# A change to a kernel

A Trainium2 kernel in raw Bass. Each change is traced through the code before it is run; then its result is given, and at the end why.

## The inputs

From the reference program:

~~~python
kernel_name = 'mk_decoder_postln_d1_seqx_r8_0944d7'
~~~

The reference program's inputs, by name, type and shape:

~~~text
x: float32 [4, 256, 256]
ctx_1024: float32 [4, 256, 128]
L0_attn_wq: float32 [256, 256]
L0_attn_bq: float32 [256]
L0_attn_wk: float32 [256, 256]
L0_attn_bk: float32 [256]
L0_attn_wv: float32 [256, 256]
L0_attn_bv: float32 [256]
L0_attn_wg: float32 [256, 256]
L0_attn_bg: float32 [256]
L0_attn_wo: float32 [256, 256]
L0_attn_bo: float32 [256]
L0_attn_gn_w: float32 [256]
L0_attn_gn_b: float32 [256]
L0_attn_gamma: float32 [16]
L0_xattn_in_proj_w: float32 [256, 128]
L0_xattn_conv_w: float32 [256, 4]
L0_xattn_conv_b: float32 [256]
L0_xattn_x_proj_w: float32 [40, 256]
L0_xattn_dt_proj_w: float32 [256, 8]
L0_xattn_dt_proj_b: float32 [256]
L0_xattn_A_log: float32 [256, 16]
L0_xattn_D: float32 [256]
L0_ffn_Wg: float32 [8, 256]
L0_ffn_W1: float32 [896, 256]
L0_ffn_W2: float32 [256, 896]
L0_ffn_W3: float32 [896, 256]
L0_ffn_A1: float32 [8, 32, 256]
L0_ffn_B1: float32 [8, 896, 32]
L0_ffn_A2: float32 [8, 32, 896]
L0_ffn_B2: float32 [8, 256, 32]
L0_ffn_A3: float32 [8, 32, 256]
L0_ffn_B3: float32 [8, 896, 32]
~~~

## The kernel

This version passes the check below. Parts that the changes do not touch are left out, as marked.

~~~python
import concourse.bass as bass
from concourse import mybir
from contextlib import ExitStack
B, S, H = 4, 256, 256
P = 128
NT, NH2 = S // P, H // P
HEADS, DH = 16, 16
GH = P // DH
DI, DS, DR, DC = 256, 16, 8, 4
E, R, F = 8, 32, 896
FM = F // P
EPS = 1e-5
NR = 2 * E + 2
UN = 2
UNITS = 2 * DS // UN
RING = 4
# ... lines 17 to 19 left out
for _n, _w in (("bq", 2), ("bk", 2), ("bg", 2), ("gnw", 2), ("gnb", 2), ("cw", 2 * DC), ("cb", 2),
               ("dtb", 2), ("D", 2), ("alog", 2 * DS)):
# ... lines 22 to 28 left out
    _at += _w
NFFW = _at
SPLIT = ("W1", "W3", "B1", "B3")
BLOCK = F // 2
BLOCKS = len(SPLIT) * 2 * F // BLOCK
PER_W = 2 * F // BLOCK
FF_PIECES = [("W1",), ("W3",), ("B3",), ("A1", "A3"), ("A2",), ("W2",), ("B2",)]
# ... lines 36 to 42 stand in the diff
    r1_ready=7, r1_pow=1, r1_shift=1, r2_shift=1, x1_ready=2, z_tanh=1, r2_ready=9, r2_pow=1, x2_ready=2, x2T_ready=2,
    lg_ready=1, lg_exp=1, rt_step=19,
    xf_filled=14, a_filled=2, rtT_ready=1, mk_ready=2, rw_ready=1, keep_ready=1, mk1_ready=1,
    xl_ready=1, am_ready=4, amh_ready=4, aml_ready=2, aml_pool=2,
    th_ready=14, s_ready=14, q3_ready=14, xs_ready=7, xsum_ready=7, xs_used=14,
    a2_ready=3, down_done=1, r3_ready=8, r3_pow=1, y_shift=1, y_ready=2,
# ... lines 49 to 59 stand in the diff
    uses = []
    for i in range(SLOTS):
        s, r = turn(i)
        if i == 11:
            uses += [("X2", 0)]
        if s < B and r % 2 == 0:
            uses += [("SC", PAIRS * s + 2 * r + w) for w in range(4)]
        if r == 0:
            uses += [("KN", s)] if s < B else []
            uses += [("GATE", s - 1)] if s <= B else []
            uses += [("OUT", s - 2)] if s > 1 else []
        if r == 1:
            uses += [("V", s)] if s < B else []
            uses += [("MEAN", s - 1)] if s <= B else []
        if r == 2:
            uses += [("VAR", s - 1)] if 0 < s <= B else []
            uses += [("Q", s + 1)] if 0 < s < B - 1 else []
        if r == 3:
            uses += [("KV", s)] if s < B else []
            uses += [("K", s + 1)] if s + 1 < B else []
        uses += {9: [("Z", 0)], 11: [("LG", 0), ("IN", 1)], 12: [("A1", 0), ("A3", 0)],
                 13: [("RT", 0), ("DBL", 1), ("MK", 0), ("MD", 0)], 15: [("DT", 1), ("RW", 0)]}.get(i, [])
    return uses
ROTATED = gen_order()
STAGED = [("OUT", B - 1)]
for _b in range(1, B):
    _n = [_b + 1] if _b + 1 < B else []
    STAGED += [("Z", _b)] + [("IN", n) for n in _n] + [("X2", _b), ("LG", _b)] + [("DBL", n) for n in _n] + [("A1", _b), ("RT", _b)]
    STAGED += [("DT", n) for n in _n] + [(name, _b) for name in ("MK", "MD", "A3", "RW")]
GEN = [(name, b) for name, b, _ in PRELUDE] + ROTATED + STAGED
SCORED = ROTATED.index(("SC", PAIRS * B - 1))
OWN_BANK = {("X2", 0): 5, ("A1", 0): 5, ("A3", 0): 2, ("VAR", B - 1): 0, ("RW", 0): 2}
LATE_BANK = {"VAR": 2, "KV": 3, "RT": 4, "DBL": 3, "MK": 0, "MD": 1, "GATE": 4, "OUT": 1, "MEAN": 0, "DT": 0}
LATE = [use for use in ROTATED[SCORED + 1:] if use not in OWN_BANK]
def bank_of(k, use):
    if use in OWN_BANK:
# ... lines 96 to 102 stand in the diff
EMPTIED = dict(IN=("conv_in", 3), Q=("q_ready", 2), K=("k_ready", 2), V=("v_ready", 4), DBL=("dbl_ready", 1),
               KN=("kd_ready", 1), DT=("dt_parts", 4), GATE=("gate_lin", 2), KV=("kv_ready", 1), MEAN=("gn_step", 6),
               VAR=("gn_step", 9), OUT=("r1_ready", 1), Z=("zT_ready", 1), X2=("xl_ready", 1), LG=("lg_ready", 1),
               A1=("am_ready", 3), A3=("am_ready", 4), RT=("rtT_ready", 1), MK=("mk_ready", 1), MD=("mk_ready", 2),
               RW=("rw_ready", 1))
def emptied(use):
    name, b = use
    if name == "SC":
# ... lines 111 to 113 left out
    earlier = [k for k in range(n) if GEN_AT[k] == at]
# ... lines 115 to 128 left out
def decoder_layer(nc, x, xT, ctxT, vec, rows, gammas, wattn, wssm, wdt, wroute, wff, wsp, out):
# ... lines 130 to 134 left out
    with ExitStack() as ctx:
# ... lines 136 to 139 left out
        bc_dram = nc.dram_tensor("bc_dram", (B, 2 * DS, S), f32, kind="Internal").ap()
# ... lines 141 to 145 left out
        wssm_sb = sb("wssm_sb", P, DI + 2 * (DR + 2 * DS))
# ... lines 147 to 166 left out
        nega = sb("nega", P, 2, DS)
        slots8 = sb("slots8", P, E)
        mhalf = sb("mhalf", P, 2)
# ... lines 170 to 177 left out
        dbl = sb("dbl", DR + 2 * DS, S)
        yT = sb("yT", P, 2, S)
        dt_w = sb("dt_w", P, 2, S)
        brow = sb("brow", P, 2, UN, S)
        crow = sb("crow", P, 2, UN, S)
        decay = sb("decay", P, 2, UN, S)
        ring = sb("ring", P, RING, UN, S)
# ... lines 185 to 192 left out
        x1 = sb("x1", P, B, NT, H)
        kT = sb("kT", P, 2, S)
        keysT = [kT[:], x1[:, B - 1]]
# ... lines 196 to 204 left out
        gst = sb("gst", P, 2, 6)
# ... lines 206 to 214 left out
        gshift = sb("gshift", P, 2)
# ... lines 216 to 247 left out
        spread_raw = x1[0:NR, B - 2:].rearrange("p b t h -> p (b t h)")[:, 0:5 * P]
# ... lines 249 to 261 left out
        st3, ve3, mv3, rs3, nm3 = st1, ve1, mv1, rs1, nm1
        yo = keep
        gen = [ps(f"gen{i}", P, 512) for i in range(2)]
        xf = [ps(f"xf{i}", P, 2, S) for i in range(2)]
        a2p = [ps(f"a2p{i}", P, 2, S) for i in range(2)]
        ret = ps("ret", P, 2, S)
# ... lines 268 to 274 stand in the diff
        for n in ("gen_filled", "w_vec", "w_rows", "w_gamma", "w_attn", "w_ssm", "w_dt", "w_route", "w_ff",
                  "pool_const", "dve_const", "act_const", "mask_step", "spread_const", "w_raw0", "w_raw1", "w_rawb", "act_high",
                  "w_low", "c_first0", "c_first1", "first_out"):
            sem[n] = ctx.enter_context(nc.semaphore(n))
        block = ctx.enter_context(nc.Block())
        def raw_block(w, c):
# ... lines 281 to 287 stand in the diff
        def du_of(b):
            return xpad[:, :, DC - 1:] if b == 0 else decay[:, 0]
        def tanh_of(b):
            return ring[:, 1] if b < 2 else vpad[:, 0]
        def log_of(b):
            return yT[:] if b < 2 else gth[:]
        def positive_of(b):
            return ring[:, 3] if b < 2 else vpad[:, 1]
        def zs_of(b):
            return x2[:] if b == 0 else q_sb[:]
        def gen_ready(eng, name, b):
            eng.wait_ge(sem["gen_filled"], FILLED[name, b])
            return gens[GEN_AT[FILLED[name, b] - 1]]
        def need(eng, name, b, n):
            value = b * PER[name] + n
            if value > 0:
# ... lines 304 to 317 stand in the diff
            return ap.rearrange("p (t n) -> p t n", n=n)
        def batches(eng, first, stage):
            first(0, 1)
            for b in range(1, B):
                stage(b, b - 1, b + 1 if b + 1 < B else None)
            stage(None, B - 1, None)
        @block.sync
        def _(sp):
# ... lines 326 to 329 left out
            def second_projection(w):
                if w == 3:
                    sp.wait_ge(sem["c_first0"], 16)
                    need(sp, "du_ready", 0, 1)
# ... lines 334 to 340 left out
            def spread(b):
# ... lines 342 to 344 left out
                for c in range(DS // UN):
                    need(sp, "drive_ready", b, max(2 * c - 2, 0))
                    sp.dma_start(brow[:, c % 2], of(bc_dram, b)[c * UN:(c + 1) * UN].partition_broadcast(P)
                                 ).then_inc(sem[f"b_in{c % 2}"], 16)
                    need_out(sp, b, max(2 * c - 2, 0))
                    sp.dma_start(crow[:, c % 2], of(bc_dram, b)[DS + c * UN:DS + (c + 1) * UN].partition_broadcast(P)
                                 ).then_inc(sem[f"c_in{c % 2}"], 16)
            def context(b):
                sp.wait_ge(sem["gen_filled"], FILLED["IN", b - 1])
# ... lines 354 to 368 left out
            for k, (s0, s1) in enumerate(((0, 2 * UN), (2 * UN, DS))):
                sp.dma_start(brow[:, k], of(bc_dram, 0)[k * UN:(k + 1) * UN].partition_broadcast(P)
                             ).then_inc(sem[f"b_in{k}"], 16)
                sp.dma_start(first_c[:, s0:s1], of(bc_dram, 0)[DS + s0:DS + s1].partition_broadcast(P)
                             ).then_inc(sem[f"c_first{k}"], 16)
# ... lines 374 to 392 left out
        def _(pool):
# ... lines 394 to 401 left out
            pool.memset(mhalf[:], -0.5).then_inc(pc, 1)
            pool.memset(decay[:], 0.0).then_inc(pc, 1)
# ... lines 404 to 424 left out
            def inputs(b):
                need(pool, "dt_step", b, 4)
                need(pool, "drive_ready", b, 0)
                pool.tensor_tensor(du_of(b), delta_of(b), u[:], ALU.mult).then_inc(sem["du_ready"], 1)
            def drive_unit(b, i):
                j, c = i % 2, i // 2
                if i == 0:
                    need(pool, "du_ready", b, 1)
                if j == 0:
                    need(pool, f"b_in{c % 2}", b, 16 * (c // 2 + 1))
                if i >= RING:
                    need(pool, "y_part", b, i - RING + 2)
                else:
                    need(pool, "y_part", b, 0)
                pool.tensor_tensor(ring[:, i % RING], du_of(b)[:, j].unsqueeze(1).broadcast_to([P, UN, S]),
                                   brow[:, c % 2], ALU.mult).then_inc(sem["drive_ready"], 1)
# ... lines 441 to 445 left out
            def decayed_queries(s):
# ... lines 447 to 449 left out
                else:
                    need(pool, "av_done", s - 1, 2)
                pool.tensor_tensor(qd[:], q_sb[:, :, P:], qdec[:], ALU.mult).then_inc(sem["qd_ready"], 1)
            def bias(s):
                if s == 0:
                    pool.wait_ge(sem["w_rows"], 16)
                need(pool, "xn_in", s, 16)
                pool.tensor_tensor(xb[:], xn_sb[:], bo_row.unsqueeze(1).broadcast_to([P, NT, H]), ALU.add
                                   ).then_inc(sem["xb_ready"], 1)
# ... lines 459 to 470 stand in the diff
                pool.tensor_tensor(x1[:, s], x1[:, s], gate[:], ALU.mult).then_inc(sem["ro_ready"], 1)
            def second_masks(b):
                need(pool, "am_ready", b, 4)
                mkT = mkTs[b % 2]
                for i in (2, 3):
                    need(pool, "amh_ready", b, i + 1)
# ... lines 477 to 479 left out
                pool.tensor_tensor(mkT[:, 1], mkT[:, 0], mkT[:, 1], ALU.add).then_inc(sem["mk1_ready"], 1)
            def first(b, nb):
                drive_unit(b, 0)
                drive_unit(b, 1)
                decayed_queries(0)
                bias(0)
                split_low(0, 0)
                split_low(0, 1)
                for i in range(SLOTS):
                    s, r = turn(i)
# ... lines 490 to 497 stand in the diff
                        root(s - 2, ve1, rs1, "r1_ready", 7, "r1_pow")
                    if r == 2 and 0 < s <= B:
                        root(s - 1, gvar, grs, "gn_step", 9, "gn_pow")
                    if r == 3 and 0 < s <= B:
                        gated(s - 1)
                    if r == 3 and 1 < s < B:
                        bias(s - 1)
# ... lines 505 to 513 left out
                    if i == 17:
                        bias(B - 1)
            def stage(b, fb, nb):
                for n, (m, k) in enumerate(MAIN):
# ... lines 518 to 521 left out
                    if b is not None:
                        for i in SCANS[n]:
                            if i + 2 < UNITS:
                                drive_unit(b, i + 2)
                    if k == 1:
# ... lines 527 to 531 left out
                        pool.tensor_tensor(xs[:, n % 4], fq[:, m % 2], ratioT[:], ALU.mult).then_inc(sem["xs_ready"], 1)
                        early = MAIN.index((m, 0))
                        need(pool, "xs_ready", fb, m + 1)
                        pool.tensor_tensor(xsums[m], xs[:, early % 4], xs[:, n % 4], ALU.add
# ... lines 536 to 549 left out
        def _(act):
            act.wait_ge(sem["w_vec"], 16)
            act.activation(nega[:], v_("alog").rearrange("p (j n) -> p j n", j=2), ACT.Exp).then_inc(sem["act_const"], 1)
            act.wait_ge(sem["dve_const"], 3)
            act.wait_ge(sem["pool_const"], 1)
            def decays(b, i):
                j, c = i % 2, i // 2
                if i == 0:
# ... lines 558 to 564 stand in the diff
                    need(act, *emptied(previous(1, GEN.index(("Z", 1)))))
# ... lines 566 to 576 stand in the diff
                                   ).then_inc(sem["decay_ready"], 1)
            def bank(b, name):
                return v3(gen_ready(act, name, b), S)
            def conv_input(b):
                g = bank(b, "IN")
                if b == 1:
                    need(act, "drive_ready", b, 0)
                act.activation(xpad[:, :, DC - 1:], g, ACT.Copy).then_inc(sem["conv_in"], 1)
                for j in range(2):
                    act.activation(cv[:, j], g[:, j], ACT.Identity, bias=cbh[:, j:j + 1],
                                   scale=cwh[:, j, DC - 1:DC]).then_inc(sem["conv_in"], 1)
# ... lines 588 to 591 left out
            def queries(s):
                g = bank(s, "Q")
                need(act, "qd_ready", s, 0)
                for t in range(2):
                    act.activation(q_sb[:, t], g[:, t], ACT.Identity, bias=v_("bq")[:, t:t + 1]).then_inc(sem["q_ready"], 1)
            def keys(s):
                g = bank(s, "K")
                for t in range(2):
                    act.activation(keysT[s % 2][:, t], g[:, t], ACT.Identity, bias=v_("bk")[:, t:t + 1]
                                   ).then_inc(sem["k_ready"], 1)
            def low_rank(b):
                g = bank(b, "DBL")
                need(act, "bc_out", b, 0)
                act.activation(dbl[:], g[0:DR + 2 * DS, 0], ACT.Copy).then_inc(sem["dbl_ready"], 1)
            def positive(b, g):
                for j in range(2):
                    act.activation(positive_of(b)[:, j], g[:, j], ACT.Relu, bias=v_("dtb")[:, j:j + 1]).then_inc(sem["dt_parts"], 1)
            def softplus_exp(b):
                g = bank(b, "DT")
                if b == 1:
                    need(act, "r2_ready", b - 1, 2)
                for j in range(2):
                    act.activation(log_of(b)[:, j], g[:, j], ACT.Abs, bias=v_("dtb")[:, j:j + 1]).then_inc(sem["dt_parts"], 1)
                positive(b, g)
                need(act, "dt_parts", b, 2)
                act.activation(tanh_of(b), log_of(b), ACT.Exp, scale=-1.0).then_inc(sem["dt_exp"], 1)
            def softplus_log(b):
                need(act, "dt_exp", b, 1)
                act.activation(log_of(b), tanh_of(b), ACT.Ln, bias=1.0).then_inc(sem["dt_log"], 1)
            def gate_tanh(s):
                g = bank(s, "GATE")
                need(act, "ro_ready", s, 0)
                for t in range(2):
                    act.activation(glin[:, t], g[:, t], ACT.Identity, bias=bgh[:, t:t + 1], scale=0.5
# ... lines 626 to 628 left out
            def start_y(b):
                if b > 0:
                    need(act, "r2_ready", b - 1, 2)
                for j in range(2):
                    act.activation(yT[:, j], u[:, j], ACT.Copy, scale=v_("D")[:, j:j + 1]).then_inc(sem["y_init"], 1)
            def z_columns(b):
                g = bank(b, "Z")
                need(act, "y_part", b, 1)
                act.activation(zT[:], g, ACT.Copy, scale=0.5).then_inc(sem["zT_ready"], 1)
            def attended(s):
                need(act, "r1_shift", s, 1)
                for t in range(NT):
                    act.activation(x1[:, s, t], xb[:, t], ACT.Identity, bias=nm1[:, t:t + 1], scale=rs1[:, t:t + 1]
# ... lines 642 to 645 left out
            def am_high(fb, which):
                for i in which:
# ... lines 648 to 650 left out
                    act.activation(am[:, 0, AM_ORDER[i]], am_full[:, AM_ORDER[i]], ACT.Copy).then_inc(sem["amh_ready"], 1)
            def masked(s, t):
                if s > 0:
                    act.wait_ge(sem["gen_filled"], FILLED["SC", PAIRS * (s - 1) + 4 * t + 3])
                need(act, "q_ready", s, t + 1)
                for a in range(2):
                    last = act.activation(qm[:, t, a], q_sb[:, t], ACT.Copy, scale=parity[:, a:a + 1])
                last.then_inc(sem["qm_ready"], 1)
            def split_high(w, c):
                if c == 0:
                    if w == 3:
                        act.wait_ge(sem["w_rawb"], 16 * PER_W)
                    else:
                        act.wait_ge(sem[f"w_raw{w % 2}"], 32 if w == 2 else 16)
                act.activation(wflat[:, 0, w, c * BLOCK:(c + 1) * BLOCK], raw_block(w, c), ACT.Copy
                               ).then_inc(sem["act_high"], 1)
            def drive_rows(b, c):
# ... lines 668 to 677 stand in the diff
                if b > 0:
                    need(act, "qd_ready", B, 0)
                act.activation(zs_of(b), x1[:, b], ACT.Tanh, scale=0.5).then_inc(sem["z_tanh"], 1)
            def first(b, nb):
                conv_input(b)
                conv_tanh(b)
                queries(0)
# ... lines 685 to 691 left out
                act.activation(spreadw[:].rearrange("q i p -> q (i p)"), spread_raw, ACT.Copy).then_inc(sem["spread_const"], 1)
                act.activation(le[:, 0, 0:2], mhalf[:], ACT.Exp).then_inc(sem["act_const"], 1)
# ... lines 694 to 702 left out
                for i in range(SLOTS):
# ... lines 704 to 706 left out
                    for unit in FIRST_UNITS.get(i, ()):
                        if 0 < unit < UNITS - 2:
                            decays(b, unit + 2)
                        if unit % 2 == 0 and unit // 2 + 2 < UNITS // 2:
                            drive_rows(b, unit // 2 + 2)
                    if r == 3 and 0 < s <= B:
                        norm_lin(s - 1)
# ... lines 714 to 719 stand in the diff
                    if r == 2 and s + 1 < B:
                        queries(s + 1)
                    if r == 3 and s + 1 < B:
                        masked(s + 1, 0)
                        keys(s + 1)
                    if i in HIGH_ACT:
                        split_high(*HIGH_ACT[i])
# ... lines 727 to 754 left out
            def normed(b):
                need(act, "r2_shift", b, 1)
                for t in range(NT):
                    act.activation(x2[:, t], r2[:, t], ACT.Identity, bias=nm[:, t:t + 1], scale=rs[:, t:t + 1]
                                   ).then_inc(sem["x2_ready"], 1)
            def turned(b):
                g = bank(b, "X2")
                act.activation(x2T[:], g, ACT.Copy).then_inc(sem["x2T_ready"], 1)
            def rounded(b):
                g = bank(b, "X2")
                act.activation(x2ss[b % 2][:, 0], g, ACT.Copy).then_inc(sem["x2T_ready"], 1)
# ... lines 766 to 768 left out
            def routed(b):
                g = gen_ready(act, "RT", b)
                act.activation(rtT[:], g[0:NR, 0:S], ACT.Copy).then_inc(sem["rtT_ready"], 1)
            def spread(b):
                if b == 0:
                    act.wait_ge(sem["w_low"], 2 * PER_W)
                for i, name in enumerate(("MK", "MD")):
                    act.activation(mkTs[b % 2][:, i], bank(b, name), ACT.Copy).then_inc(sem["mk_ready"], 1)
            def ratios(b):
                need(act, "xs_ready", b, 0)
                g = gen_ready(act, "RW", b)
                act.activation(ratioT[:], g[:, 0:S], ACT.Copy).then_inc(sem["rw_ready"], 1)
            def finished(fb):
                need(act, "y_shift", fb, 1)
                for t in range(NT):
                    act.activation(yo[:, t], r3[:, t], ACT.Identity, bias=nm3[:, t:t + 1], scale=rs3[:, t:t + 1]
# ... lines 785 to 787 left out
            def stage(b, fb, nb):
                for n in range(len(MAIN)):
# ... lines 790 to 793 left out
                    act.activation(fth[:, n % 2], xf[XF_BANK[n]][:, 0], ACT.Tanh, scale=0.5
                                   ).then_inc(sem["th_ready"], 1)
                    if b is not None:
                        for i in SCANS[n]:
                            if i + 2 < UNITS:
# ... lines 799 to 807 left out
                    if n == 4:
                        need(act, "r3_ready", fb, 0)
                        need(act, "y_out", fb, 0)
                        act.activation(keep[:], x2[:], ACT.Copy).then_inc(sem["keep_ready"], 1)
# ... lines 812 to 844 left out
        def _(pe):
# ... lines 846 to 856 left out
            def xf_free(fb, n):
                m, k = MAIN[n]
                if k == 1:
                    need(pe, "q3_ready", fb, MAIN.index((m, 0)) + 1)
                elif m >= 2:
                    need(pe, "q3_ready", fb, MAIN.index((m - 2, 1)) + 1)
# ... lines 863 to 873 left out
            def context(b):
                need(pe, "ctx_in", b, 16)
                g = v3(gen_use("IN", b), S)
# ... lines 877 to 879 left out
            def low_rank(b):
                g = v3(gen_use("DBL", b), S)
                need(pe, "u_ready", b, 1)
                for j in range(2):
                    last = mm(g[0:DR + 2 * DS, 0], w_xp[:, j], u[:, j], start=(j == 0), stop=(j == 1))
                last.then_inc(sem["gen_filled"], 1)
            def step_size(b):
                g = v3(gen_use("DT", b), S)
# ... lines 888 to 891 left out
            def token_values(s):
                g = v3(gen_use("V", s), H)
# ... lines 894 to 897 left out
            def token_keys(s):
                g = v3(gen_use("KN", s), H)
# ... lines 900 to 917 left out
            def start_y(b, fb):
                need(pe, "y_init", b, 2)
                if fb is not None:
                    need(pe, "am_ready", fb, 3)
                for j in range(2):
                    last = flip_add(slice(j * P, (j + 1) * P), yT[:, j], j == 0, False)
# ... lines 924 to 930 stand in the diff
                for s in range(UN):
                    last = flip_add(slice(j * P, (j + 1) * P), ring[:, i % RING, s], False, i >= UNITS - 2 and s == UN - 1)
                last.then_inc(sem["y_part"], 1)
            def base(fb, n):
                m, k = MAIN[n]
                xf_free(fb, n)
# ... lines 937 to 940 left out
                for half in range(2):
                    for t in range(2):
                        for i, (wp, xp) in enumerate(PARTS):
                            mm(xf[XF_BANK[n]][:, half], wsplit[:, wp, half, t, m * P:(m + 1) * P], x2ss[fb % 2][:, xp, t],
                               start=(half == 0 and t == 0 and i == 0), stop=False)
            def hidden(fb, n, based):
# ... lines 947 to 949 left out
                o = xf[XF_BANK[n]]
# ... lines 951 to 965 left out
            def shrink(fb, n):
                m, k = MAIN[n]
                if k == 0:
                    need(pe, "q3_ready", fb, n + 1)
                else:
                    need(pe, "xs_ready", fb, m + 1)
                if n == 0:
# ... lines 973 to 978 stand in the diff
                last.then_inc(sem["xs_used"], 1)
            def down(fb, m):
                need(pe, "xsum_ready", fb, m + 1)
                if m == 0:
                    if fb > 0:
                        need(pe, "r3_ready", fb - 1, 2)
                    else:
                        need(pe, "ro_lin", B - 1, 2)
                for t in range(NT):
                    mm(ret[:, t], xsums[m][:, t * P:(t + 1) * P], W2[:, m], start=(m == 0 and t == 0), stop=False)
# ... lines 989 to 994 left out
            def scores(s, t):
# ... lines 996 to 998 left out
                banks = [gen_use("SC", PAIRS * s + 4 * t + w) for w in range(4)]
                for chunk in range(2):
                    cs = slice(chunk * P, (chunk + 1) * P)
                    for w in range(4):
                        rows_ = slice(32 * w, 32 * w + 32)
                        done = mm(banks[w][:, chunk * S:(chunk + 1) * S].rearrange("p (a i) -> p a i", a=2),
                                  keysT[s % 2][rows_, t, cs], qm[rows_, t, :, cs], start=True, stop=True)
# ... lines 1006 to 1016 stand in the diff
                    for p_ in range(2):
                        for w in range(4):
                            last = mm(o[32 * w:32 * w + 32, t, cs],
                                      vpad[:, chunk, p_, t * P + 32 * w:t * P + 32 * w + 32], sc[:, w, 2 * chunk + p_],
                                      start=(t == 0 and chunk == 0 and p_ == 0), stop=(p_ == 1 and chunk == 0))
                if t == 1:
# ... lines 1023 to 1026 left out
                last.then_inc(sem["av_done"], 1)
# ... lines 1028 to 1034 left out
            def group_mean(s):
                g = gen_use("MEAN", s)
                need(pe, "gn_step", s, 5)
                mm(g[:, 0:4], headavg[:], gmv[:].rearrange("p t s -> p (t s)"), start=True, stop=True
                   ).then_inc(sem["gen_filled"], 1)
            def group_var(s):
                g = gen_use("VAR", s)
                need(pe, "gn_step", s, 8)
                mm(g[:, 0:2], headavg[:], gsq[:], start=True, stop=True).then_inc(sem["gen_filled"], 1)
            def attention_out(s):
                g = v3(gen_use("OUT", s), H)
                need(pe, "ro_ready", s, 1)
                for t in range(NT):
                    for k in range(2):
                        last = mm(g[:, t], x1[:, s, k, t * P:(t + 1) * P], wo[:, k], start=(k == 0), stop=(k == 1))
# ... lines 1050 to 1059 left out
            def first(b, nb):
# ... lines 1061 to 1063 left out
                project(0, "Q", wq)
                project(0, "K", wk)
# ... lines 1066 to 1072 left out
                project(1, "Q", wq)
                start_y(b, None)
                pe.wait_ge(sem["pool_const"], CONSTS)
                for i in range(SLOTS):
# ... lines 1077 to 1085 left out
                    for unit in FIRST_UNITS.get(i, ()):
                        if unit > 1:
                            add_states(b, unit - 2)
                    if i == 9:
                        add_states(b, UNITS - 2)
                        add_states(b, UNITS - 1)
# ... lines 1092 to 1102 left out
                    if r == 2 and 0 < s <= B:
                        group_var(s - 1)
                        if s + 1 < B:
                            project(s + 1, "Q", wq)
                    if r == 3 and s < B:
                        chunk_state(s)
                        if s + 1 < B:
                            project(s + 1, "K", wk)
# ... lines 1111 to 1150 left out
            def end_sum(fb):
                need(pe, "a2_ready", fb, 3)
                for t in range(NT):
                    for k in range(2):
                        last = mm(ret[:, t], a2m[:, 0, k, t * P:(t + 1) * P], B2[:, k], start=False, stop=(k == 1))
# ... lines 1156 to 1207 left out
        def _(dve):
            dc = sem["dve_const"]
            dve.wait_ge(sem["w_vec"], 16)
            dve.tensor_scalar(bgh[:], v_("bg"), 0.5, None, ALU.mult).then_inc(dc, 1)
            dve.tensor_scalar(cwh[:].rearrange("p j k -> p (j k)"), v_("cw"), 0.5, None, ALU.mult).then_inc(dc, 1)
            dve.tensor_scalar(cbh[:], v_("cb"), 0.5, None, ALU.mult).then_inc(dc, 1)
            dve.wait_ge(sem["act_const"], 1)
            dve.tensor_scalar(nega[:], nega[:], -1.0, None, ALU.mult).then_inc(dc, 1)
            dve.wait_ge(dc, 4)
            def masks(h0, h1):
                for h in range(h0, h1):
                    dve.tensor_tensor_scan(dmask[:, h], gamma_sb[:, h:h + 1].broadcast_to([P, P]), ident[:], 0.0,
                                           ALU.mult, ALU.add).then_inc(sem["mask_step"], 1)
            def bank(name, b, n):
                return v3(gen_ready(dve, name, b), n)
            def conv(b, i0=0, i1=2 * DC - 2):
                need(dve, "conv_in", b, 3)
                for k in range(DC - 1):
                    for j in range(2):
# ... lines 1227 to 1231 left out
                        dve.scalar_tensor_tensor(cv[:, j], xpad[:, j, k:k + S], cwh[:, j, k:k + 1], cv[:, j],
                                                 ALU.mult, ALU.add).then_inc(sem["conv_step"], 1)
            def conv_gate(b):
                need(dve, "conv_tanh", b, 1)
                dve.scalar_tensor_tensor(u[:], tanh_of(b), 1.0, cv[:], ALU.add, ALU.mult).then_inc(sem["u_ready"], 1)
            def token_values(s):
                g = bank("V", s, H)
                pairs = lambda ap: ap.rearrange("p (w a d) -> p w a d", a=2, d=DH)
                need(dve, "av_done", s, 0)
                for t in range(NT):
                    for p_ in range(2):
                        dve.tensor_tensor(pairs(vpad[:, t, p_])[:, :, p_], pairs(g[:, t])[:, :, p_],
                                          pairs(bv_row)[:, :, p_], ALU.add).then_inc(sem["v_ready"], 1)
            def token_keys(s):
                g = bank("KN", s, H)
                heads = lambda ap: ap.rearrange("p (h d) -> p h d", d=DH)
                dve.tensor_tensor(heads(kd), heads(g[:, 0]), dmask[:, :, P - 1:P].broadcast_to([P, HEADS, DH]), ALU.mult
                                  ).then_inc(sem["kd_ready"], 1)
            def step_small(b):
                d = delta_of(b)
                need(dve, "dt_exp", b, 1)
                dve.tensor_scalar(d, tanh_of(b), 1.0, -1.0, ALU.add, ALU.add).then_inc(sem["dt_step"], 1)
                need(dve, "dt_step", b, 1)
                dve.tensor_tensor(d, tanh_of(b), d, ALU.subtract).then_inc(sem["dt_step"], 1)
            def step_sum(b):
# ... lines 1257 to 1259 left out
                dve.tensor_tensor(d, d, log_of(b), ALU.add).then_inc(sem["dt_step"], 1)
                need(dve, "dt_step", b, 3)
                need(dve, "dt_parts", b, 4)
                dve.tensor_tensor(d, d, positive_of(b), ALU.add).then_inc(sem["dt_step"], 1)
            def chunk_state(s):
                g = bank("KV", s, P)
                need(dve, "av_done", s, 0)
                dve.tensor_tensor(kv[:], g[:, 0:2], headblk[:].unsqueeze(1).broadcast_to([P, 2, P]), ALU.mult
                                  ).then_inc(sem["kv_ready"], 1)
            def gate_silu(b):
                need(dve, "gate_tanh", b, 1)
                dve.scalar_tensor_tensor(gate[:], gth[:], 1.0, glin[:], ALU.add, ALU.mult).then_inc(sem["gate_ready"], 1)
            def scan(b, i):
                flat = lambda ap: ap.rearrange("p n t -> p (n t)")
                need(dve, "decay_ready", b, UN * (i + 1))
                need(dve, "drive_ready", b, i + 1)
                bank_ = flat(decay_of(b, i))
                dve.tensor_tensor_scan(bank_, bank_, flat(ring[:, i % RING]), 0.0, ALU.mult, ALU.add
                                       ).then_inc(sem["state_ready"], 1)
            def times_c(b, i):
                c = i // 2
                need(dve, f"c_in{c % 2}", b - 1, 16 * (c // 2 + 1))
                need(dve, "state_ready", b, i + 1)
                dve.tensor_tensor(ring[:, i % RING], decay_of(b, i), crow[:, c % 2], ALU.mult).then_inc(sem["out_dve"], 1)
            def decayed(s, i):
                g = gen_ready(dve, "SC", PAIRS * s + i)
                if i >= 4:
                    need(dve, "av_done", s, 1)
                else:
                    need(dve, "av_done", s, 0)
                dve.tensor_tensor(sc[:, i % 4].rearrange("p (c a) i -> p c a i", c=2),
                                  g.rearrange("p (c a i) -> p c a i", c=2, a=2),
                                  dmask[:, 2 * i:2 * i + 2].unsqueeze(1).broadcast_to([P, 2, 2, P]),
                                  ALU.mult).then_inc(sem["sc_ready"], 1)
            def masked_inputs(b, which):
# ... lines 1295 to 1297 left out
                for i in which:
# ... lines 1299 to 1302 left out
                    dve.tensor_tensor(am_full[:, slot], g, mkTs[b % 2][:, slot % 2], ALU.mult
# ... lines 1304 to 1310 left out
            def norm_stats(b, src, st_, mv_, ve_, ready, n):
                need(dve, ready, b, n)
                for t in range(NT):
                    dve.bn_stats(st_[:, t], src[:, t]).then_inc(sem[ready], 1)
                need(dve, ready, b, n + 2)
                dve.memset(ve_[:], EPS).then_inc(sem[ready], 1)
                for t in range(NT):
                    dve.bn_aggr(mv_[:, t], st_[:, t]).then_inc(sem[ready], 1)
                need(dve, ready, b, n + 5)
                dve.tensor_tensor(ve_[:], mv_[:, :, 1], ve_[:], ALU.add).then_inc(sem[ready], 1)
            def norm_shift(b, mv_, rs_, nm_, pow_, done):
# ... lines 1322 to 1338 stand in the diff
                masks(0, 8)
                conv(b)
                conv_gate(b)
                dve.wait_ge(sem["pool_const"], 10)
                dve.tensor_reduce(parity[:], headblk[:].rearrange("p (w a d) -> p a d w", a=2, d=DH)[:, :, 0], AX.X, ALU.add
                                  ).then_inc(dc, 1)
# ... lines 1345 to 1351 left out
                dve.tensor_tensor(du_of(b), delta_of(b), u[:], ALU.mult).then_inc(sem["du_ready"], 1)
                dve.wait_ge(sem["mask_step"], HEADS)
                token_keys(0)
                for t in range(2):
                    dve.tensor_tensor_scan(qdec[:, t], gamma_sb[:, HEADS + t:HEADS + t + 1].broadcast_to([P, P]),
                                           zero[:].broadcast_to([P, P]), 1.0, ALU.mult, ALU.add).then_inc(sem["mask_step"], 1)
                for i in range(SLOTS):
# ... lines 1359 to 1366 left out
                    for unit in units[:1]:
                        first_scan(b, unit)
                    if r == 3 and 0 < s <= B:
                        group_scale(s - 1)
                    if r == 1 and s > 1:
                        attended(s - 2)
# ... lines 1373 to 1381 stand in the diff
                        token_keys(s)
                    if r == 1:
                        if s < B:
                            token_values(s)
                        if s <= B:
                            group_mean(s - 1)
# ... lines 1388 to 1414 left out
                g = bank("X2", b, S)
                dve.tensor_tensor(x2ss[b % 2][:, 1], g, x2ss[b % 2][:, 0], ALU.subtract).then_inc(sem["xl_ready"], 1)
            def end_sum(fb):
                need(dve, "down_done", fb, 1)
                need(dve, "keep_ready", fb, 1)
                for t in range(NT):
                    dve.scalar_tensor_tensor(r3[:, t], ret[:, t], share[:, t:t + 1], keep[:, t], ALU.mult, ALU.add
                                             ).then_inc(sem["r3_ready"], 1)
# ... lines 1423 to 1429 stand in the diff
                    dve.bn_aggr(gmv[:, t], gst[:, t]).then_inc(sem["gn_step"], 1)
            def group_mean(s):
                g = gen_ready(dve, "MEAN", s)
                dve.tensor_tensor(gavg[:], g[:, 0:4].rearrange("p (t s) -> p t s", t=2), geps[:], ALU.add
                                  ).then_inc(sem["gn_step"], 1)
                need(dve, "gn_step", s, 6)
                dve.tensor_tensor(gdev[:], gmv[:, :, 0], gavg[:, :, 0], ALU.subtract).then_inc(sem["gn_step"], 1)
                need(dve, "gn_step", s, 7)
                dve.tensor_tensor(gsq[:], gdev[:], gdev[:], ALU.mult).then_inc(sem["gn_step"], 1)
            def group_var(s):
                g = gen_ready(dve, "VAR", s)
                dve.tensor_tensor(gvar[:], g[:, 0:2], gavg[:, :, 1], ALU.add).then_inc(sem["gn_step"], 1)
            def group_scale(s):
                need(dve, "gn_pow", s, 1)
                need(dve, "ro_lin", s, 0)
                dve.tensor_tensor(gscale[:], grs[:], v_("gnw"), ALU.mult).then_inc(sem["gn_step"], 1)
                need(dve, "gn_step", s, 10)
                dve.tensor_tensor(gms[:], gscale[:], gavg[:, :, 0], ALU.mult).then_inc(sem["gn_step"], 1)
                need(dve, "gn_step", s, 11)
                dve.tensor_tensor(gshift[:], v_("gnb"), gms[:], ALU.subtract).then_inc(sem["gn_step"], 1)
            def attended(s):
# ... lines 1451 to 1453 left out
                dve.tensor_tensor(xb[:], g, xb[:], ALU.add).then_inc(sem["r1_ready"], 1)
                norm_stats(s, xb, st1, mv1, ve1, "r1_ready", 1)
            def z_gate(b):
                need(dve, "z_tanh", b, 1)
                dve.scalar_tensor_tensor(zs_of(b), zs_of(b), 1.0, x1[:, b], ALU.add, ALU.mult).then_inc(sem["r2_ready"], 1)
            def crossed(b):
                need(dve, "y_part", b, UNITS + 1)
                need(dve, "zT_ready", b, 1)
                need(dve, "keep_ready", b, 0)
                dve.tensor_tensor(r2[:], acc[:], zT[:], ALU.mult).then_inc(sem["r2_ready"], 1)
                need(dve, "r2_ready", b, 2)
                dve.tensor_tensor(r2[:], r2[:], x1[:, b], ALU.add).then_inc(sem["r2_ready"], 1)
            def stage(b, fb, nb):
                if fb > 0:
                    end_sum(fb - 1)
                for n in range(len(MAIN)):
# ... lines 1470 to 1481 left out
                    for i in units[:1]:
                        scan(b, i)
                        times_c(b, i)
                    o = xf[XF_BANK[n]]
                    need(dve, "th_ready", fb, n + 1)
                    dve.scalar_tensor_tensor(fs[:, n % 2], fth[:, n % 2], 1.0, o[:, 0], ALU.add, ALU.mult
# ... lines 1488 to 1497 left out
                    dve.tensor_tensor(product, fs[:, n % 2], o[:, 1], ALU.mult).then_inc(sem["q3_ready"], 1)
                    for i in units[1:]:
                        scan(b, i)
# ... lines 1501 to 1527 left out
                dve.tensor_tensor(a2m[:, 0], a2m[:, 0], a2m[:, 1], ALU.add).then_inc(sem["a2_ready"], 1)
# ... lines 1529 to 1535 left out
            def second_input(fb, k):
                need(dve, "xs_used", fb, len(MAIN) - 1 + k)
                need(dve, "mk1_ready", fb, 1)
                dve.tensor_tensor(a2m[:, k], a2p[k][:], mkTs[fb % 2][:, k], ALU.mult).then_inc(sem["a2_ready"], 1)
            def route(b, part_):
# ... lines 1541 to 1545 left out
                wide = lambda ap: ap.unsqueeze(2).broadcast_to([P, NT, E])
                slots = slots8[:].unsqueeze(1).broadcast_to([P, NT, E])
                if part_ == 0:
# ... lines 1549 to 1552 left out
                    did(dve.scalar_tensor_tensor(eq[:], lg[:], 0.0, slots, ALU.is_equal, ALU.mult))
                    did(dve.tensor_reduce(t1[:], eq[:], AX.X, ALU.max))
                    did(dve.tensor_tensor(mk0, eq[:], wide(t1[:]), ALU.is_equal))
                if part_ == 1:
                    need(dve, "lg_exp", b, 1)
                    did(dve.tensor_reduce(top[:, :, 0], le[:], AX.X, ALU.max))
                    did(dve.scalar_tensor_tensor(pr[:], mk0, -4.0, le[:], ALU.mult, ALU.add))
                    did(dve.tensor_reduce(top[:, :, 1], pr[:], AX.X, ALU.max))
                    did(dve.tensor_tensor(eq[:], pr[:], wide(top[:, :, 1]), ALU.is_equal))
                    did(dve.tensor_tensor(eq[:], eq[:], slots, ALU.mult))
# ... lines 1563 to 1566 left out
                    did(dve.tensor_tensor(ratio[:], top[:, :, 1], t2[:], ALU.mult))
                    did(dve.tensor_copy(ratio_high.bitcast(f32r), ratio[:]))
                    did(dve.tensor_tensor(ratio_low, ratio[:], ratio_high, ALU.subtract))
                if part_ == 2:
                    did(dve.tensor_tensor(t1[:], top[:, :, 0], top[:, :, 1], ALU.add))
                    did(dve.reciprocal(t2[:], t1[:]))
                    did(dve.scalar_tensor_tensor(share[:], top[:, :, 0], 0.5, t2[:], ALU.mult, ALU.mult))
# ... lines 1574 to 1611 left out
~~~

## The check

Each version is built for the chip and then run in the instruction-level simulator with its race detector on. The run must end, and the outputs must be finite and agree with the reference within bounds. A version can fail by a data race, a semaphore race, a deadlock, NaN or inf, wrong values, a read of memory that it has not written, or a refusal by the build. The simulator fills memory that was never written with NaN and refuses most reads of bytes that still belong to an earlier tile.

## Change 1, to the kernel above

~~~diff
--- before.py
+++ after.py
@@ -36,7 +36,7 @@
 PER = dict(
     x_in0=16, x_in1=16, xn_in=16, ctx_in=16, bc_out=16, b_in0=64, b_in1=64, c_in0=64, c_in1=64, y_out=16,
     conv_in=3, conv_step=6, conv_tanh=1, u_ready=1, dbl_ready=1, dt_parts=4, dt_exp=1, dt_log=1, dt_step=4,
-    du_ready=1, decay_ready=2 * DS, drive_ready=UNITS, state_ready=UNITS, out_ready=UNITS, out_dve=UNITS,
+    du_ready=1, decay_ready=2 * DS, drive_ready=UNITS, state_ready=UNITS, out_dve=UNITS, av_copy=2,
     y_init=2, y_part=UNITS + 1, zT_ready=1,
     q_ready=2, qm_ready=2, qd_ready=1, k_ready=2, gate_lin=2, gate_tanh=1, gate_ready=1, v_ready=4, kd_ready=1,
     kv_ready=1, sc_ready=8, av_done=2, gn_step=12, gn_pow=1, ro_lin=2, ro_ready=1, xb_ready=1,
@@ -49,11 +49,10 @@
 )
 GIVEN = ("xs_used", "xsum_ready", "r3_ready", "a2_ready", "xs_ready", "s_ready", "q3_ready", "y_out")
 PAIRS = HEADS // 2
-PRELUDE = [("IN", 0, 0), ("Q", 0, 1), ("K", 0, 2), ("DBL", 0, 3), ("DT", 0, 4), ("V", 0, 0), ("KN", 0, 1),
-           ("SC", 0, 2), ("SC", 1, 3), ("SC", 2, 4), ("SC", 3, 0), ("Q", 1, 1)]
+PRELUDE = [("IN", 0, 0), ("Q", 0, 1), ("K", 0, 2), ("DBL", 0, 3), ("DT", 0, 0), ("V", 0, 2), ("KN", 0, 1),
+           ("SC", 0, 3), ("SC", 1, 0), ("SC", 2, 2), ("SC", 3, 1), ("Q", 1, 3)]
 SLOTS = 18
 FIRST_UNITS = {0: (0,), 1: (1, 2), 2: (3, 4), 3: (5, 6), 4: (7,), 5: (8, 9), 6: (10, 11), 7: (12, 13), 8: (14, 15)}
-FIRST_DVE = (4, 9, 15)
 def turn(i):
     return (i + 2) // 4, (i + 2) % 4
 def gen_order():
@@ -96,7 +95,7 @@
         return OWN_BANK[use]
     if use in LATE:
         return LATE_BANK[use[0]]
-    return (2, 3, 4, 0, 1)[[u for u in ROTATED[:k + 1] if u not in OWN_BANK].index(use) % 5]
+    return (0, 2, 1, 3)[[u for u in ROTATED[:k + 1] if u not in OWN_BANK].index(use) % 4]
 GEN_AT = [at for _, _, at in PRELUDE] + [bank_of(k, use) for k, use in enumerate(ROTATED)]
 GEN_AT += [{"X2": 1, "DBL": 1, "DT": 1, "A1": 5, "A3": 1}.get(name, 0) for name, _ in STAGED]
 FILLED = {use: n + 1 for n, use in enumerate(GEN)}
@@ -268,7 +267,7 @@
         acc = ps("acc", P, 2, S)
         flat2 = lambda t: t[:].rearrange("p t s -> p (t s)")
         gens = [gen[0][:], gen[1][:], flat2(a2p[0]), flat2(xf[0]), flat2(xf[1]), flat2(acc)]
-        rets = [a2p[1], ret]
+        att = a2p[1]
         first_c = am[:].bitcast(f32).rearrange("p a k n t -> p (a k n) t")
         wflat = wsplit[:].rearrange("p q w t f -> p q w (t f)")
         sem = {n: ctx.enter_context(nc.semaphore(n)) for n in PER}
@@ -281,7 +280,7 @@
             return b3_raw[c][:, 0:BLOCK] if w == 3 else raw[w % 2][:, c * BLOCK:(c + 1) * BLOCK]
         def decay_of(b, i):
             if b == 0:
-                return decay[:, i % 2]
+                return xf[1][:] if i % 2 == 0 else ret[:]
             return v3(gens[1], S) if i % 2 == 0 else ret[:]
         def delta_of(b):
             return dt_w[:] if b % 2 == 0 else decay[:, 1]
@@ -304,14 +303,6 @@
                 eng.wait_ge(sem[name], value + (name in GIVEN))
         def need_out(eng, b, units):
             need(eng, "out_dve", b - 1, units)
-        def first_turn(i):
-            return [k for k in range(UNITS) if (k in FIRST_DVE) == (i in FIRST_DVE)].index(i)
-        def first_c_read(eng, i):
-            mine = [k for k in range(UNITS) if (k in FIRST_DVE) == (i in FIRST_DVE)]
-            if i == mine[0]:
-                eng.wait_ge(sem["c_first0"], 16)
-            if i == [k for k in mine if k >= 4][0]:
-                eng.wait_ge(sem["c_first1"], 16)
         def of(ap, b):
             return ap[b]
         def v3(ap, n):
@@ -459,12 +450,6 @@
             def root(b, src, dst, ready, n, done):
                 need(pool, ready, b, n)
                 pool.tensor_tensor(dst[:], src[:], mhalf[:], ALU.pow).then_inc(sem[done], 1)
-            def first_times_c(b, i):
-                j, c = i % 2, i // 2
-                first_c_read(pool, i)
-                need(pool, "state_ready", b, i + 1)
-                unit = ring[:, i % RING]
-                pool.tensor_tensor(unit, unit, first_c[:, c * UN:(c + 1) * UN], ALU.mult).then_inc(sem["out_ready"], 1)
             def gated(s):
                 need(pool, "ro_lin", s, 2)
                 need(pool, "gate_ready", s, 1)
@@ -490,8 +475,6 @@
                     for unit in FIRST_UNITS.get(i, ()):
                         if unit + 2 < UNITS:
                             drive_unit(b, unit + 2)
-                        if unit not in FIRST_DVE:
-                            first_times_c(b, unit)
                     if r == 1 and 0 < s < B:
                         decayed_queries(s)
                     if r == 1 and s > 1:
@@ -558,7 +541,8 @@
                     need(act, "dt_step", b, 4)
                 to = decay_of(b, i)
                 if b == 0:
-                    need(act, "state_ready", b, max(i - 1, 0))
+                    if i >= 2:
+                        act.wait_ge(sem["first_out"], i - 1)
                 elif i >= 2:
                     need(act, "out_dve", b - 1, i - 1)
                 elif i == 0 and b == 1:
@@ -566,11 +550,10 @@
                 elif i == 0:
                     need(act, "am_ready", b - 1, 4)
                 elif b == 1:
-                    need(act, "ro_lin", B - 1, 2)
+                    act.wait_ge(sem["first_out"], UNITS)
                 else:
                     need(act, "r3_ready", b - 2, 2)
-                if b > 0:
-                    act.activation(to[:, :, 0:1], mhalf[:].unsqueeze(2), ACT.Copy, scale=0.0)
+                act.activation(to[:, :, 0:1], mhalf[:].unsqueeze(2), ACT.Copy, scale=0.0)
                 for n in range(UN):
                     s_ = c * UN + n
                     act.activation(to[:, n, 1:], delta_of(b)[:, j, 1:], ACT.Exp, scale=nega[:, j, s_:s_ + 1]
@@ -668,10 +651,15 @@
                 need(act, "drive_ready", b, 2 * c - 2)
                 act.dma_start(brow[:, c % 2], of(bc_dram, b)[c * UN:(c + 1) * UN].partition_broadcast(P)
                               ).then_inc(sem[f"b_in{c % 2}"], 16)
+            def attention_copy(s):
+                need(act, "av_done", s, 2)
+                for t in range(2):
+                    act.activation(x1[:, s, t], att[:, t], ACT.Copy).then_inc(sem["av_copy"], 1)
             def norm_lin(s):
                 need(act, "gn_step", s, 12)
+                need(act, "av_copy", s, 2)
                 for t in range(2):
-                    act.activation(x1[:, s, t], rets[s % 2][:, t], ACT.Identity, bias=gshift[:, t:t + 1],
+                    act.activation(x1[:, s, t], x1[:, s, t], ACT.Identity, bias=gshift[:, t:t + 1],
                                    scale=gscale[:, t:t + 1]).then_inc(sem["ro_lin"], 1)
             def z_input(b):
                 need(act, "x1_ready", b, 2)
@@ -714,6 +702,7 @@
                     if r == 0 and 0 < s < B:
                         masked(s, 1)
                     if r == 0 and 0 < s <= B:
+                        attention_copy(s - 1)
                         gate_tanh(s - 1)
                     if r == 2 and s > 1:
                         attended(s - 2)
@@ -924,7 +913,7 @@
                 last.then_inc(sem["y_part"], 1)
             def add_states(b, i):
                 if b == 0:
-                    pe.wait_ge(sem["first_out" if i in FIRST_DVE else "out_ready"], first_turn(i) + 1)
+                    pe.wait_ge(sem["first_out"], i + 1)
                 else:
                     need_out(pe, b, i + 1)
                 j = i % 2
@@ -973,6 +962,8 @@
                     need(pe, "am_ready", fb, 4)
                     if fb == 0:
                         need(pe, "rw_ready", fb, 1)
+                        need(pe, "av_copy", B - 1, 2)
+                        need(pe, "gn_step", B - 1, 2)
                 for t in range(2):
                     last = mm(a2p[k][:, t], A2[:, m, t * P:(t + 1) * P], xs[:, n % 4], start=(m == 0 and t == 0),
                               stop=(m == FM - 1))
@@ -1006,11 +997,12 @@
                         if chunk == 1:
                             done.then_inc(sem["gen_filled"], 1)
             def values(s, t):
-                o = rets[s % 2]
+                o = att
                 need(pe, "sc_ready", s, 4 * t + 4)
                 if t == 0:
-                    if s > 1:
-                        need(pe, "ro_lin", s - 2, 2)
+                    if s > 0:
+                        need(pe, "av_copy", s - 1, 2)
+                        need(pe, "gn_step", s - 1, 2)
                     need(pe, "v_ready", s, 4)
                 for chunk in range(2):
                     cs = slice(chunk * P, (chunk + 1) * P)
@@ -1322,17 +1314,13 @@
                 need(dve, pow_, b, 1)
                 dve.scalar_tensor_tensor(nm_[:], mv_[:, :, 0], -1.0, rs_[:], ALU.mult, ALU.mult).then_inc(sem[done], 1)
             def first_scan(b, i):
-                flat = lambda ap: ap.rearrange("p n t -> p (n t)")
-                need(dve, "decay_ready", b, UN * (i + 1))
-                need(dve, "drive_ready", b, i + 1)
-                unit = ring[:, i % RING]
-                dve.tensor_tensor_scan(flat(unit), flat(decay[:, i % 2]), flat(unit), 0.0,
-                                       ALU.mult, ALU.add).then_inc(sem["state_ready"], 1)
-                if i in FIRST_DVE:
-                    c = i // 2
-                    first_c_read(dve, i)
-                    need(dve, "state_ready", b, i + 1)
-                    dve.tensor_tensor(unit, unit, first_c[:, c * UN:(c + 1) * UN], ALU.mult).then_inc(sem["first_out"], 1)
+                scan(b, i)
+                c = i // 2
+                if c in (0, 2) and i % 2 == 0:
+                    dve.wait_ge(sem[f"c_first{c // 2}"], 16)
+                need(dve, "state_ready", b, i + 1)
+                dve.tensor_tensor(ring[:, i % RING], decay_of(b, i), first_c[:, c * UN:(c + 1) * UN], ALU.mult
+                                  ).then_inc(sem["first_out"], 1)
             def first(b, nb):
                 dve.wait_ge(sem["w_gamma"], 16)
                 dve.wait_ge(sem["pool_const"], 4)
@@ -1373,9 +1361,9 @@
                     if i == 0:
                         for k in range(4):
                             decayed(0, k)
-                    if s < B:
-                        decayed(s, 2 * r)
-                        decayed(s, 2 * r + 1)
+                    if s < B and r % 2 == 0:
+                        for k in range(4):
+                            decayed(s, 2 * r + k)
                     for unit in units[1:]:
                         first_scan(b, unit)
                     if r == 0 and s < B:
@@ -1423,7 +1411,7 @@
             def group_stats(s):
                 need(dve, "av_done", s, 2)
                 for t in range(2):
-                    dve.bn_stats(gst[:, t], rets[s % 2][:, t]).then_inc(sem["gn_step"], 1)
+                    dve.bn_stats(gst[:, t], att[:, t]).then_inc(sem["gn_step"], 1)
                 need(dve, "gn_step", s, 2)
                 dve.memset(geps[:, :, 1], EPS).then_inc(sem["gn_step"], 1)
                 for t in range(2):
~~~

### Trace

1. The diff in order.
- `PER`: `out_ready` goes, `av_copy=2` comes.
- `PRELUDE` and `bank_of`: rotation over banks (0,2,1,3); bank 4 (`xf[1]`) leaves it. `FIRST_DVE` goes.
- `rets` becomes `att = a2p[1]`.
- `decay_of(0,i)`: SBUF `decay` becomes `xf[1]`/`ret`.
- `first_turn`, `first_c_read` and Pool's `first_times_c` go.
- `decays`: waits on `first_out`; the zero column is now written for b=0 too.
- `attention_copy` copies `att` to `x1[:, s]`; `norm_lin` works in place.
- `add_states`, `shrink`, `values`: new waits.
- `first_scan`: scan in PSUM, product on Vector for every unit.
- `decayed`: four at a time on even r.
- `group_stats` reads `att`.

2. Zero column for b=0. `to[:, :, 0:1]` is [P,2,1] and `mhalf[:].unsqueeze(2)` is [P,2,1], written as fp32 to PSUM by ScalarE, which is legal. The value is -0.5·0, a zero, so the flattened scan restarts at n=1. Columns 1: come from the two Exp writes. Every column of 256 is written before the scan. The copy carries no increment, but it precedes the Exp instructions on ScalarE's strict FIFO, and the scan waits for `decay_ready` 2(i+1).

3. Reuse of a decay bank. `decays(0,2)` waits `first_out >= 1`: the product of unit 0 has finished reading `xf[1]`. `decays(0,9)` waits 8, so unit 7 is done with `ret`. `decays(0,15)` waits 14, so unit 13 is done. The count equals the old `state_ready` count i-1, and the product runs directly after its scan on Vector. Before unit 0 nobody uses bank 4 or `ret`, since `PRELUDE` names only 0 to 3.

4. Product and ring. `scan` writes `decay_of`, increments `state_ready`, and the product waits for i+1. It takes one PSUM and one SBUF input, both [P,2,256], and writes `ring[:, i % 4]`. c=0 waits `c_first0` (rows 0..3, c 0 and 1); c=2 waits `c_first1` (rows 4..15). Pool's `drive_unit(i)` for i>=4 waits `y_part` i-2, that is start_y plus units 0..i-4. `add_states(i)` waits `first_out` i+1. The removed Pool waits guarded only the removed product.

5. Who next takes bank 4? `("RT",0)` at slot 13, then `("GATE",3)` at slot 14. PE has by slot 9 run `add_states(b, UNITS - 1)`, waiting `first_out` 16, so Vector has left both banks. For `ret`, `decays(1,1)` waits `first_out` 16. The handling of a bank with no earlier entry lies in left-out lines, though bank 5 already has such a first use.

6. Prelude banks. IN 0, Q 1, K 2, DBL 3, DT 0 (after `conv_in` 3), V 2 (after `k_ready` 2), KN 1 (after `q_ready`), SC0 3, SC1 0, SC2 2, SC3 1, Q1 3. Can Q1 deadlock? It needs `sc_ready` 1, from `decayed(0,0)` at Vector slot 0, behind `first_scan(0)`. That scan needs decays 0, drive 0 and `c_first0`, none of which lies behind PE's `project(1,"Q")`. The place of `keys(0)` on ScalarE is left out.

7. Rotation, first trips. Indices 0..3: SC4..7 in 0,2,1,3. SC7 needs Q1 emptied by ScalarE's `queries(1)`, in slot 0 (`r == 2 and s + 1 < B`), after `drive_rows(0,2)`, which needs `drive_ready` 2: drives 0 and 1 are done. Slot 1: KV0 0, K1 2. Slot 2: SC8..11 in 1,3,0,2, behind SC6, SC7, KV0 and K1, all emptied by slot 1. KN1 1, GATE0 3 follow decayed (1,0) and (1,1).

8. Middle trip, slot 4. SC in 1,3,0,2 follows KN1, GATE0, V1, MEAN0, emptied in slots 2 and 3. VAR0 takes bank 1 behind `decayed(1,4)`, which waits `av_done(1,1)`. Is `values(1,0)` ahead of `group_var` on PE? The old rotation made Q(s+1) reuse SC4's bank, needing the same value, and the printed `group_var` and `project` are adjacent, so `values` was already ahead.

9. Last trip. Index 39 is Z0, bank 3; index 43 (SC 3 of s=3, slot 10) reuses it, so scores wait for `zT_ready`; formerly only KN3 did. Index 50 is IN1, bank 1; index 54 (SC 7) reuses it, while the old VAR(2) waited for `conv_in`. The calls of `z_columns(0)` and `conv_input(1)` are left out; no printed line puts a dependence on those scores ahead of them. LG0 (49) was waited for by SC 54 before and is by 53 now, within the same group of four.

10. `decayed` in fours: r=0 gives 0..3, r=2 gives 4..7; slot 0 first runs 0..3 apart, so `sc_ready` is still 8 per s. Pairs 4..7 wait `av_done(s,1)` before overwriting `sc`.

11. `att` reuse. `values(s,0)` waits `av_copy` 2s and `gn_step` 12(s-1)+2, for s=1: 2 and 2. Slot 2 on ScalarE: `decays(0,6)` waits `first_out` 5, which Vector gives after `decayed(1,0..3)`; those need `values(0,1)`, which waits on no copy. Then `attention_copy(0)` runs. There is no cycle. `shrink` waits `av_copy` 8 and `gn_step` 38 before writing `a2p[1]`.

12. `x1` as target. `keysT[1]` is `x1[:, 3]`; `attention_copy(3)` waits `av_done(3,2)`, after the last scores. `spread_raw` (x1[2:]) was copied before the loop, and `keys(1)` already overwrites part of it. `norm_lin` waits `av_copy(s,2)` before the in-place pass.

13. Two readers of `att`. `attention_copy(s)` and `group_stats(s)` both wait only `av_done(s,2)`; nothing orders ScalarE's read against Vector's. The bytes are only read, so values are safe by access order. The Trainium skill's PSUM page warns that two engines reading one bank and quadrant at once collide on the chip. Whether the check's detector counts a read against a read is not shown. This is the one unclosed exposure.

14. `decay[:,0]` and `decay[:,1]` serve as `du_of(1)` and `delta_of(1)`. Batch 0 no longer touches them, so that hazard shrinks. `sem["first_out"]` now has one incrementer, Vector, up to 16.

15. Weighing. Every write-read pair traced has a wait; counts agree. The riskiest new access is the early read of `att` beside `group_stats`; its reuse is closed by `need(pe, "av_copy", s - 1, 2)` and `need(pe, "gn_step", s - 1, 2)`, leaving read against read. If a failure comes, that conflict is the likeliest, then a cycle through unseen ScalarE placement. A pass is the forecast.

Verdict before the run: it passes the check (chance of passing: 69 in 100).

### Result

The version failed with a data race.

~~~text
PsumBankConflict: PSUM bank conflict (core 0): Activation READ(a2p1) and the earlier DVE READ(a2p1) both use PSUM bank 5, partitions 0-31, and nothing orders them: the earlier instruction is DVE instruction #66 and engine Activation is only synchronized with DVE instructions through #63.
Prior Instruction I-4135 : DVE BNStats out=[dt.float32@gst_set+6:[[12, 128], [1, 6]]] in=[dt.float32@a2p1_set+256:[[512, 128], [1, 256]]]  update:S[gn_step]++1
Current Instruction I-812 : ACT Activation wait:S[av_done]>=2 out=[dt.float32@x1_set:[[2048, 128], [1, 256]]] in=[dt.float32@a2p1_set:[[512, 128], [1, 256]], 0, 1, 0] func=ActivationFunctionType.Copy  update:S[av_copy]++1
~~~

## Trying a fix

Step 13 found it: `attention_copy` (I-812) and the `BNStats` of `group_stats` (I-4135, DVE #66) both read `a2p1`, bank 5, while Activation knows DVE only through #63. The repair tried here orders the readers; `gn_step` already counts both statistics.

~~~diff
--- before.py
+++ after.py
@@ -654,4 +654,5 @@
             def attention_copy(s):
                 need(act, "av_done", s, 2)
+                need(act, "gn_step", s, 2)
                 for t in range(2):
                     act.activation(x1[:, s, t], att[:, t], ACT.Copy).then_inc(sem["av_copy"], 1)
~~~

The copy now starts after both `bn_stats` of its sequence: `gn_step` reaches 12s+2 only then, and step 3 is itself ordered behind that count. The new risk is a cycle if Vector needs a later ScalarE result before `group_stats`. `gate_tanh`, directly behind the copy, already waits for the fills that Vector's `decayed` and `token_keys` read, so this is unlikely, except around the unseen placements of slot 14. A second hidden fault remains possible. Chance of passing: 77 in 100.

The patched version passed the check.

The run confirms that an order between the copy and both statistics clears the conflict and brings no cycle or second fault; the patched version was not run on a chip. The calls of `group_stats` stand in left-out lines, so the argument against a cycle could not be finished from the printed code; the run settles it. The patch cures the fault. It gives up any overlap of `attention_copy` with the two `bn_stats` of `group_stats`. The `gn_step` waits in `values` and `shrink`, and the copy's own `av_done` wait, now look redundant, but no run tested dropping them.

## Why change 1 failed

The deciding rule comes from the Trainium skill's PSUM page: two engines may not be in one bank and quadrant at once, two reads included. Different columns do not help; while both instructions use that bank and quadrant, only an order between them does.

In the kernel before the change ScalarE read `rets[s % 2]` only in `norm_lin`, behind `need(act, "gn_step", s, 12)`, so after the statistics.

On a chip, if the reads overlap, the page gives error status 1004 and mostly wrong data. Not run there.

The trace in hindsight. Step 13 reached the exact pair, then let it go with "Whether the check's detector counts a read against a read is not shown". That was taken to leave room for a pass. The PSUM page says that read-read pairs raise the collision, and the check counts a PSUM bank conflict as a data race.

"The bytes are only read, so values are safe by access order" does not carry over to the chip by that page: colliding readers mostly get wrong data.

Step 15 rightly says that the `av_copy` and `gn_step` waits in `values` close only the reuse and leave read against read, and it names that conflict as the likeliest failure. Its error is the weighing: an unclosed conflict should have made a failure the forecast. The message shows it for `s = 0`.

The bank, index and semaphore counts in steps 3, 8, 9 and 11 hold on recount. The cycle through unseen ScalarE placement did not appear: the patched version ran to its end, even with one more wait on ScalarE.

To carry over. When a change adds a second engine's read of a PSUM bank, look for an order between the two readers, by a wait of one on the other or by a chain of waits; a common wait on the producer, or waits of the next writer on both, leave the same bank and quadrant open to a collision.
